# Tail of the expert phase: early piecewise load of the last group's residual sums, split semaphores for the final scatter-add turn, and the final cast shared between two engines

A Trainium2 kernel in raw Bass, reviewed for correctness before it was run.

## The reference

~~~python
import numpy as np
import jax
import jax.numpy as jnp
def _softmax(x, axis=-1):
    return jax.nn.softmax(x, axis=axis)
def _gelu(x):
    return jax.nn.gelu(x, approximate=True)
def _silu(x):
    return jax.nn.silu(x)
def _sigmoid(x):
    return jax.nn.sigmoid(x)
def _layernorm(x, axis=-1, eps=1e-05):
    m = jnp.mean(x, axis=axis, keepdims=True)
    v = jnp.var(x, axis=axis, keepdims=True)
    return (x - m) / jnp.sqrt(v + eps)
def _scatter_add(tgt, idx, src, axis=0):
    return tgt.at[idx].add(src)
def _segment_sum(src, seg, n):
    return jax.ops.segment_sum(src, seg, n)
kernel_name = 'mk_prb_d1_jaxref_r4_37ef63'
def setup_inputs(seed: int=0):
    np.random.seed(seed)
    _w = jnp.asarray
    def _L0_attn_setup():
        import jax, jax.numpy as jnp
        import numpy as np
        B, S, E, H = (4, 1024, 256, 16)
        D = E // H
        def _xavier(key, out_f, in_f):
            lim = float(np.sqrt(6.0 / (in_f + out_f)))
            return jax.random.uniform(key, (out_f, in_f), jnp.float32, -lim, lim)
        def _feature_map(t):
            return jax.nn.elu(t) + 1.0
        key = jax.random.key(seed)
        ks = jax.random.split(key, 9)
        x = jax.random.normal(ks[0], (B, S, E), jnp.float32)
        Wq = _xavier(ks[1], E, E)
        Wk = _xavier(ks[2], E, E)
        Wv = _xavier(ks[3], E, E)
        Wo = _xavier(ks[4], E, E)
        bq = jnp.zeros((E,), jnp.float32)
        bk = jnp.zeros((E,), jnp.float32)
        bv = jnp.zeros((E,), jnp.float32)
        bo = jnp.zeros((E,), jnp.float32)
        return {'x': x, 'Wq': Wq, 'bq': bq, 'Wk': Wk, 'bk': bk, 'Wv': Wv, 'bv': bv, 'Wo': Wo, 'bo': bo}
    _L0_attn_in = _L0_attn_setup()
    def _L0_ffn_setup():
        import jax, jax.numpy as jnp
        import numpy as np
        N, T, D = (4, 1024, 256)
        NUM_EXPERTS = 8
        EXPERT_CAP = 2.0
        MLP_RATIO = 4
        HIDDEN = MLP_RATIO * D
        key = jax.random.key(seed)
        k1, k2, k3, k4 = jax.random.split(key, 4)
        x = jax.random.normal(k1, (N, T, D), dtype=jnp.float32)
        gate_w = jax.random.truncated_normal(k2, -2.0, 2.0, (D, NUM_EXPERTS), dtype=jnp.float32) * 0.02
        w1 = jax.random.normal(k3, (NUM_EXPERTS, D, HIDDEN), dtype=jnp.float32) * 0.02
        w2 = jax.random.normal(k4, (NUM_EXPERTS, HIDDEN, D), dtype=jnp.float32) * 0.02
        return {'x': x, 'gate_w': gate_w, 'w1': w1, 'w2': w2}
    _L0_ffn_in = _L0_ffn_setup()
    _d = {'L0_attn_x': _L0_attn_in['x'], 'L0_attn_Wq': _L0_attn_in['Wq'], 'L0_attn_bq': _L0_attn_in['bq'], 'L0_attn_Wk': _L0_attn_in['Wk'], 'L0_attn_bk': _L0_attn_in['bk'], 'L0_attn_Wv': _L0_attn_in['Wv'], 'L0_attn_bv': _L0_attn_in['bv'], 'L0_attn_Wo': _L0_attn_in['Wo'], 'L0_attn_bo': _L0_attn_in['bo'], 'L0_ffn_gate_w': _L0_ffn_in['gate_w'], 'L0_ffn_w1': _L0_ffn_in['w1'], 'L0_ffn_w2': _L0_ffn_in['w2']}
    _x0 = _d['L0_attn_x']
    _d['L0_attn_x'] = jax.random.normal(jax.random.fold_in(jax.random.key(seed), 1), (16, 1024, 256), dtype=_x0.dtype)
    del _x0
    return _d
def reference(L0_attn_x, L0_attn_Wq, L0_attn_bq, L0_attn_Wk, L0_attn_bk, L0_attn_Wv, L0_attn_bv, L0_attn_Wo, L0_attn_bo, L0_ffn_gate_w, L0_ffn_w1, L0_ffn_w2):
    def _L0_attn_ref(x, Wq, bq, Wk, bk, Wv, bv, Wo, bo):
        import jax, jax.numpy as jnp
        import numpy as np
        B, S, E, H = (4, 1024, 256, 16)
        D = E // H
        def _xavier(key, out_f, in_f):
            lim = float(np.sqrt(6.0 / (in_f + out_f)))
            return jax.random.uniform(key, (out_f, in_f), jnp.float32, -lim, lim)
        def _feature_map(t):
            return jax.nn.elu(t) + 1.0
        b, s, _ = x.shape
        Q = (x @ Wq.T + bq).reshape(b, s, H, D)
        K = (x @ Wk.T + bk).reshape(b, s, H, D)
        V = (x @ Wv.T + bv).reshape(b, s, H, D)
        Q = _feature_map(Q)
        K = _feature_map(K)
        KV = jnp.einsum('bshd,bshe->bhde', K, V)
        K_sum = K.sum(axis=1)
        Z = 1.0 / (jnp.einsum('bshd,bhd->bsh', Q, K_sum) + 1e-06)
        out = jnp.einsum('bshd,bhde,bsh->bshe', Q, KV, Z)
        out = out.reshape(b, s, E)
        out = out @ Wo.T + bo
        return out
    def _L0_ffn_ref(x, gate_w, w1, w2):
        import jax, jax.numpy as jnp
        import numpy as np
        N, T, D = (4, 1024, 256)
        NUM_EXPERTS = 8
        EXPERT_CAP = 2.0
        MLP_RATIO = 4
        HIDDEN = MLP_RATIO * D
        x = x.astype(jnp.float32)
        n, t, d = x.shape
        k = int(EXPERT_CAP * t / NUM_EXPERTS)
        scores = jnp.einsum('ntd,de->nte', x, gate_w)
        probs = jax.nn.softmax(scores, axis=-1)
        probs = jnp.transpose(probs, (0, 2, 1))
        g, m = jax.lax.top_k(probs, k)
        xin = jax.vmap(lambda xb, mb: xb[mb])(x, m)
        h = jax.nn.gelu(jnp.einsum('nekd,edf->nekf', xin, w1))
        h = jnp.einsum('nekf,efd->nekd', h, w2)
        weighted = g[..., None] * h
        flat_idx = (m + jnp.arange(n, dtype=m.dtype)[:, None, None] * t).reshape(-1)
        out = jnp.zeros((n * t, d), dtype=jnp.float32).at[flat_idx].add(weighted.reshape(-1, d))
        out = out.reshape(n, t, d)
        return out.astype(jnp.bfloat16)
    x = L0_attn_x
    xn = _layernorm(x, axis=-1)
    x = x + _L0_attn_ref(xn, L0_attn_Wq, L0_attn_bq, L0_attn_Wk, L0_attn_bk, L0_attn_Wv, L0_attn_bv, L0_attn_Wo, L0_attn_bo) + _L0_ffn_ref(xn, L0_ffn_gate_w, L0_ffn_w1, L0_ffn_w2)
    return x
_drawn_inputs = setup_inputs
def setup_inputs(seed=0):
    import zlib
    import numpy as np
    out = dict(_drawn_inputs(seed))
    spreads = {'L0_attn_bq': (0.0, 0.8),
     'L0_attn_bk': (0.0, 0.8),
     'L0_attn_bv': (0.0, 0.1),
     'L0_attn_bo': (0.0, 0.1)}
    factors = {'L0_attn_Wq': 7.54, 'L0_attn_Wk': 4.179}
    for name, (base, spread) in spreads.items():
        noise = np.random.default_rng([zlib.crc32(name.encode()), seed]).standard_normal(out[name].shape)
        drawn = base * np.exp(spread * noise) if base else spread * noise
        out[name] = jnp.asarray(drawn.astype(out[name].dtype))
    for name, factor in factors.items():
        out[name] = (out[name] * factor).astype(out[name].dtype)
    return out
~~~

## The kernel before

This version passed the check below.

Parts that the change does not touch are left out, as marked.

~~~python
from contextlib import ExitStack
import concourse.bass as bass
from concourse import mybir
ALU = mybir.AluOpType
ACT = mybir.ActivationFunctionType
F32 = mybir.dt.float32
F16 = mybir.dt.float16
BF16 = mybir.dt.bfloat16
U32 = mybir.dt.uint32
I32 = mybir.dt.int32
AX = mybir.AxisListType
ds = bass.ds
P = 128
S = 1024
D = 256
E = 8
HID = 1024
CAP = 2 * S // E
HD = 16
NT = S // P
DC = D // P
HC = HID // P
HALF = NT // 2
XSCALE = 2.0 ** 11
EXP_MASK = 0x7F800000
TOP = 8
class Counts:
    def __init__(self):
        self.of = {}
    def add(self, sem, per, step, credit):
        self.of[sem.name] = (per, step, credit)
        return sem
# ... lines 33 to 35 left out
    def credit(self, sem):
        per, step, credit = self.of[sem.name]
        return credit * step
def held(eng, value):
    return value if isinstance(value, int) else eng.to_reg(value)
def block_program(nc, x, Wq, bq, Wk, bk, Wv, bv, Wo, bo, gate_w, w1, w2, out, table, mix, acc):
    NB = x.shape[0]
    NE = NB * E
    LAG = 2
    XR = 3
    QR = LAG + 1
    GB = 4
    NG = NB // GB
    NBODY = 4 * NG
    PIECE_NB = NB // 2
    PIECES = 32 // PIECE_NB
    ROUNDS = CAP // TOP
    TURNS = 3
    HEADS = D // HD
    QUAD = 32
# ... lines 56 to 61 left out
    INST = [(0, GB), (GB, 2 * GB), (2 * GB, NB)]
    PREP = INST[0][1]
# ... lines 64 to 70 left out
    with ExitStack() as whole:
        def sem(name):
            return whole.enter_context(nc.semaphore(name))
        counts = Counts()
        at, credit = counts.at, counts.credit
        def event(name, per=1, step=1, credit=0):
            return counts.add(sem(name), per, step, credit)
        def sb_in(ctx):
            return lambda name, shape, dt: ctx.enter_context(nc.sbuf_tensor(name, shape, dt))
        def ps_in(ctx):
            return lambda name, shape, dt=F32: ctx.enter_context(nc.psum_tensor(name, shape, dt))
# ... lines 82 to 194 left out
        def keep_places(dve, k):
            lanes = slice(0, 2 * rows_of(k))
            dve.wait_ge(taken, at(taken, k, ROUNDS - 1))
            nc.vector.tensor_scalar(topf[lanes, :], topu[lanes, :], rowoff[lanes, k:k + 1], None, ALU.add).then_inc(kept, 1)
        def turn_picks(pe, k, bank):
            lanes = 2 * rows_of(k)
# ... lines 201 to 219 left out
        def merge_halves(dve, k, bank):
# ... lines 221 to 234 left out
            v.tensor_tensor(wins, ranked[:, 0, :, 0:n], second[:, 0, :, :], ALU.max).then_inc(merge_step, 1)
            v.tensor_tensor(far, far, second[:, 1, :, :], ALU.add).then_inc(merge_step, 1)
            dve.wait_ge(merge_step, at(merge_step, k, 3))
            for dst, src in ((gains, wins), (picks, far)):
# ... lines 239 to 243 left out
        with ExitStack() as ctx:
# ... lines 245 to 387 left out
            def _(sp):
# ... lines 389 to 528 left out
                for h in range(2):
                    value = held(sp, at(row_out[h], NB - 1))
                    sp.wait_ge(consts, 1)
                    sp.wait_ge(row_out[h], value)
                    value = held(sp, at(mix_out[h], NB - 1))
                    sp.wait_ge(consts, 1)
                    sp.wait_ge(mix_out[h], value)
            @block.gpsimd
            def _(pool):
                g = nc.gpsimd
                for ev in (*row_out, *mix_out, *piece_done, xm_done, veps_done, rstd_done, *x_turned, kv_done, k_done, kv_used,
                           kv_out, gsub_done, q_proj, qraw_done, q_done, shifted, den, kv_turned, qz_done, mix_done,
                           gel_done, hlo_done, y_mm, y_done, wlo_done, *fin_out):
                    pool.sem_inc(ev, credit(ev))
                g.memset(bias_raw[:, :], 0.0).then_inc(consts, 1)
# ... lines 544 to 568 left out
                def norm(n):
                    value = held(pool, at(aggr_done, n))
                    pool.wait_ge(consts, 1)
                    pool.wait_ge(aggr_done, value)
                    g.tensor_scalar(veps[:, :], moments[:, :, 1], 1e-5, None, ALU.add).then_inc(veps_done, 1)
                    pool.wait_ge(veps_done, at(veps_done, n))
                    pool.wait_ge(rstd_done, at(rstd_done, n, -1))
# ... lines 576 to 589 left out
                def blocks_of(m):
# ... lines 591 to 593 left out
                    g.tensor_copy(kvs[:, :, :], kvring[:, ds(m % QR, 1), :, :].rearrange("p o c t -> p (o c) t")).then_inc(kvs_done, 1)
                    value = held(pool, at(kvs_done, m))
                    pool.wait_ge(consts, 1)
                    pool.wait_ge(kvs_done, value)
# ... lines 598 to 602 left out
                def add_bo(m, u):
                    pool.wait_ge(x2_in, at(x2_in, m))
                    tiles = x2ring[:, ds(m % 2, 1), 2 * u:2 * u + 2, :].rearrange("p o j d -> p (o j) d")
                    g.tensor_tensor(tiles, tiles, bo_all[:, :].unsqueeze(1).to_broadcast([P, 2, D]), ALU.add).then_inc(bo_done, 1)
                for n in range(NB):
                    for j in range(HALF, NT):
# ... lines 609 to 634 left out
            def _(act):
                a = nc.scalar
                act.wait_ge(wprep, at(wprep, 0, 8))
                for i, (src, dst) in enumerate(((pP[0], wq[:, 0, :, :]), (pP[1], wkv[:, 0, :, 0:D]), (pQ, wkv[:, 0, :, D:2 * D]))):
                    act.wait_ge(wturn, at(wturn, 0, i))
                    a.activation(dst, src[:, :].rearrange("p (c e) -> p c e", c=DC), ACT.Copy,
                                        scale=wsc[:, (0, 2, 2)[i]:(0, 2, 2)[i] + 1]).then_inc(whi, 1)
                a.activation(wg[:, 0, :, :], graw[:, :, :], ACT.Copy, scale=wsc[:, 1:2]).then_inc(whi, 1)
                act.wait_ge(wturn, at(wturn, 0, 3))
                a.activation(woT[:, :, :], pD[:, :].rearrange("p (c e) -> p c e", c=DC), ACT.Copy).then_inc(whi, 1)
                def high(n, j):
                    h, jj = divmod(j, HALF)
                    act.wait_ge(xm_done, at(xm_done, n, j))
                    if jj == 0:
                        act.wait_ge(row_out[h], at(row_out[h], n, -1))
                        for i in range(HALF):
                            act.wait_ge(x_turned[j + i], at(x_turned[j + i], n, -1))
                    a.activation(xhl[h][:, jj, 0, :, :].rearrange("p c t -> p (c t)"), xm[:, j % HALF, :], ACT.Copy,
                                            scale=rstd[:, j:j + 1]).then_inc(hi_done, 1)
                def keys(n, j):
# ... lines 655 to 658 left out
                    a.activation(kv1[:, j % 4, :, 0:P], pP[j % 2][:, :].rearrange("p (c t) -> p c t", c=2 * DC),
                                 ACT.Copy, scale=winv[:, 2:3]).then_inc(kv_done, 1)
                    act.wait_ge(kneg_done, at(kneg_done, n, j))
                    a.activation(ek[:, j % 2, :], ek[:, j % 2, :], ACT.Exp, scale=-1.0).then_inc(ek_done, 1)
# ... lines 663 to 673 left out
                def sums_out(n):
                    act.wait_ge(kv_used, at(kv_used, n, NT - 1))
                    a.activation(kvring[:, n % QR, :, :].rearrange("p c t -> p (c t)"), pKV[:, 0:DC * (P + 1)], ACT.Copy).then_inc(kv_out, 1)
                def shift(m):
                    act.wait_ge(den, at(den, m))
                    a.activation(dd[:, :], pE[:, 0:P], ACT.Identity, bias=eps[:, 0:1]).then_inc(shifted, 1)
                def blocks_out(m, alone=False):
                    act.wait_ge(kv_turned, at(kv_turned, m))
                    a.activation(kvT[:, :, :].rearrange("p c t -> p (c t)"), banks_kv[not alone][:, 0:DC * P], ACT.Copy).then_inc(kvT_done, 1)
                def folded_out(m, alone=False):
                    act.wait_ge(mo_mm, at(mo_mm, m))
                    a.activation(mo[:, :, :].rearrange("p c d -> p (c d)"), banks_mo[not alone][:, :], ACT.Copy).then_inc(mo_done, 1)
                act.wait_ge(consts, at(consts, 0, 9))
                act.wait_ge(rstd_done, at(rstd_done, 0))
# ... lines 688 to 730 left out
            def _(dve):
# ... lines 732 to 740 left out
                def moments_of(n):
                    value = held(dve, at(veps_done, n, -1))
                    dve.wait_ge(consts, 1)
                    dve.wait_ge(veps_done, value)
                    if not (isinstance(n, int) and n == 0):
                        value = held(dve, at(xm_done, n, -1))
                        dve.wait_ge(consts, 1)
                        dve.wait_ge(xm_done, value)
                    value = held(dve, at(stat_done, n))
                    dve.wait_ge(consts, 1)
                    dve.wait_ge(stat_done, value)
# ... lines 752 to 756 left out
                v.tensor_scalar(bqT_neg[:, :], bqT[:, :], -1.0, None, ALU.mult)
                v.tensor_scalar(bqT_one[:, :], bqT[:, :], 1.0, None, ALU.add)
                v.memset(eps[:, :], 1e-6)
                for col, src in ((0, wraw[:, 0, :, :]), (2, wraw[:, 1, :, :]), (3, wraw[:, 2, :, :])):
                    v.tensor_reduce(wmax[:, col:col + 1], src, AX.XY, ALU.max, apply_absolute_value=True)
                v.tensor_reduce(wmax[:, 1:2], graw[:, :, :], AX.XY, ALU.max, apply_absolute_value=True).then_inc(wprep, 1)
                v.tensor_reduce(wmax[:, 4:5], bias_raw[:, :], AX.X, ALU.max, apply_absolute_value=True).then_inc(wprep, 1)
                v.tensor_tensor(row01[:, :], ident[:, 0:1], ident[:, 1:2], ALU.add).then_inc(wprep, 1)
                v.memset(bias_lhs[:, :], XSCALE).then_inc(wprep, 1)
                dve.wait_ge(wfold, at(wfold, 0))
# ... lines 767 to 780 left out
                for i, (src, s, hi, lo) in enumerate((
# ... lines 782 to 784 left out
                        (None, 1, wg[:, 0, :, :], wg[:, 1, :, :]))):
                    full = graw[:, :, :] if src is None else src[:, :].rearrange("p (c e) -> p c e", c=DC)
                    dve.wait_ge(whi, at(whi, 0, i))
                    v.scalar_tensor_tensor(out=lo, in0=full, scalar=wsc[:, s:s + 1], in1=hi,
# ... lines 789 to 799 left out
                v.scalar_tensor_tensor(out=bias_rows[:, :], in0=bias_hi[:, :], scalar=ident[:, 0:1],
                                                in1=bias_tmp[:, :], op0=ALU.mult, op1=ALU.add).then_inc(wprep, 1)
                v.tensor_scalar(bias_lhs[:, :], bias_lhs[:, :], row01[:, 0:1], None, ALU.mult).then_inc(wprep, 1)
                def root_of(n):
                    if not (isinstance(n, int) and n == 0):
                        dve.wait_ge(lo_done, at(lo_done, n, -1))
                    dve.wait_ge(rpow_done, at(rpow_done, n))
# ... lines 807 to 822 left out
                def gate_probs(n, h):
                    dve.wait_ge(gexp_done, at(gexp_done, n, h))
                    v.tensor_reduce(gsum[:, h, :], gexp[:, h, :, :], AX.X, ALU.add).then_inc(gsum_done, 1)
                    dve.wait_ge(gsum_done, at(gsum_done, n, h))
                    v.reciprocal(grec[:, h, :], gsum[:, h, :]).then_inc(grec_done, 1)
# ... lines 828 to 838 left out
                def k_feature(n, j):
# ... lines 840 to 842 left out
                    v.scalar_tensor_tensor(
                        out=phik[:, j % 4, :].rearrange("p (c t) -> p c t", c=DC), in0=kv1[:, j % 4, 0:DC, 0:P], scalar=0.0,
                        in1=ek[:, j % 2, :].rearrange("p (c t) -> p c t", c=DC), op0=ALU.max, op1=ALU.add).then_inc(k_done, 1)
                def invert(m):
                    dve.wait_ge(shifted, at(shifted, m))
# ... lines 848 to 857 left out
                def divide(m, u, alone=False):
                    h, c = divmod(u, DC)
                    q = qring[:, ds(m % QR, 1), c, h * HALF * P:(h + 1) * HALF * P].rearrange("p o t -> p (o t)")
                    dve.wait_ge(bcast, at(bcast, m, u))
                    v.tensor_tensor(qz[h][:, c, :], q, banks_z[not alone][u][:, :], ALU.mult).then_inc(qz_done, 1)
                def add_x(m, u, alone=False):
                    dve.wait_ge(bo_done, at(bo_done, m, u))
                    dve.wait_ge(out_mm, at(out_mm, m, u))
                    tiles = x2ring[:, ds(m % 2, 1), 2 * u:2 * u + 2, :].rearrange("p o j d -> p (o j) d")
                    v.tensor_tensor(tiles, tiles, pair(banks_o[not alone][u]), ALU.add).then_inc(mix_done, 1)
                def piece(n, q):
                    i = q % 2
# ... lines 870 to 876 left out
                def offsets():
# ... lines 878 to 883 left out
                    for k in range(3):
                        v.tensor_scalar(rowpart[:, 0, k:k + 1], rowbit[:, k, 0:1], float(S // E), float(INST[k][0] * S), ALU.mult, ALU.add)
                        last = v.tensor_scalar(rowpart[:, 1, k:k + 1], rowbit[:, k, 1:2], float(S // 2 // rows_of(k)), None, ALU.mult)
                    last.then_inc(off_step, 1)
                    dve.wait_ge(off_step, at(off_step, 1))
                    v.tensor_tensor(rowoff[:, :], rowpart[:, 0, :], rowpart[:, 1, :], ALU.add).then_inc(off_step, 1)
                def fold_scales():
                    for i in range(2):
# ... lines 892 to 917 left out
                def body(n, s2, nxt):
                    m = n - LAG
                    for j in range(NT):
# ... lines 921 to 937 left out
                        if nxt:
                            for i in ((0, 1, 2), (3, 4, 5), (6, 7))[j] if j < 3 else ():
                                stats_of(n + 1, i)
                            if j == 3:
# ... lines 942 to 1006 left out
            def _(pe):
# ... lines 1008 to 1072 left out
                def reciprocals(m, u, alone=False):
                    h, c = divmod(u, DC)
                    bank = banks_z[not alone][u]
                    if u == 0:
                        pe.wait_ge(zsplit, at(zsplit, m, 3))
                    if u == 1 and not alone:
                        pe.wait_ge(mo_done, at(mo_done, m))
                    if u >= 2:
# ... lines 1081 to 1086 left out
                def output(m, u, alone=False):
                    h = u // 2
                    bank = pair(banks_o[not alone][u])
                    if u == 0:
                        pe.wait_ge(mo_done, at(mo_done, m))
                    if u % 2 == 0:
                        pe.wait_ge(qz_done, at(qz_done, m, 2 * h + 1))
                    if u == 1 and not alone:
                        pe.wait_ge(qz_done, at(qz_done, m, 2))
                    pe.wait_ge(mix_done, at(mix_done, m, u - 2))
# ... lines 1097 to 1101 left out
                def turn_kv(m, alone=False):
                    if not alone:
                        pe.wait_ge(mix_done, at(mix_done, m, -1))
                    for c in range(DC):
                        last = t.transpose(banks_kv[not alone][:, c * P:(c + 1) * P], kvm[:, c, :], ident[:, :])
                    last.then_inc(kv_turned, 1)
                def fold_o(m, alone=False):
                    pe.wait_ge(kvT_done, at(kvT_done, m))
                    for c in range(DC):
                        last = t.matmul(banks_mo[not alone][:, c * D:(c + 1) * D], kvT[:, c, :], woT[:, c, :], start=True, stop=True)
                    last.then_inc(mo_mm, 1)
                pe.wait_ge(wprep, at(wprep, 0, 18))
# ... lines 1114 to 1180 left out
                for u in range(4):
                    output(m + 1, u, True)
        with ExitStack() as ctx:
            sb, ps = sb_in(ctx), ps_in(ctx)
            w1s.append(sb("w1s1", [P, 2, DC, HID], F16))
            w2s.append(sb("w2s1", [P, 2, HC, D], F16))
            gel = sb("gel", [P, 2, 512], F32)
            hid = sb("hid", [P, 4, 2, 512], F16)
            yo = [sb(f"yo{i}", [P, 4, D], F32) for i in range(2)]
            fmix = sb("fmix", [P, 2, 2, D], F32)
            facc = sb("facc", [P, 2, 2, D], F32)
            fffn = sb("fffn", [P, 2, 2, D], BF16)
            lmix = sb("lmix", [P, GB * NT, D], F32)
            lacc = sb("lacc", [P, GB * NT, D], F32)
            lffn = sb("lffn", [P, 2, HALF, D], BF16)
            LP = 2 * GB
            pH = [ps(f"pH{i}", [P, 512]) for i in range(4)]
            pY = [ps(f"pY{i}", [P, 2, D]) for i in range(2)]
            pN = ps("pN", [P, 512])
            pR = ps("pR", [P, 512])
            h_mm = event("h_mm", per=HC)
            hhi_done = event("hhi_done", per=HC)
            y_half = event("y_half")
            added = [event(f"added{i}", step=64) for i in range(2)]
            fin_in = [event(f"fin_in{i}", step=32) for i in range(2)]
            fin_cast = event("fin_cast")
            fin_done = event("fin_done")
            lmix_in = event("lmix_in", step=16)
            lacc_in = [event(f"lacc_in{i}", step=16) for i in range(LP)]
            lcast = event("lcast")
            ldone = event("ldone")
            lout = [event(f"lout{i}", step=16) for i in range(LP)]
            LAST = 4 * NBODY - 1
            FIN0 = 16
            G1, G2 = GB, 2 * GB
            bodies = [(0, 1, False, False), (1, G1 - 1, False, False), (G1 - 1, G1, False, False), (G1, G1 + 1, True, False),
                      (G1 + 1, G2 - 1, True, False), (G2 - 1, G2, True, False), (G2, NBODY - 1, True, False),
                      (NBODY - 1, NBODY, True, True)]
            def top_turn(b, q):
                return (1, 4 * b + q) if b < G1 else (2, 4 * (b - G1) + q) if b < G2 else (0, 0)
            last_rows = [dram[(NG - 1) * GB * S:NG * GB * S, :].rearrange("(s p) d -> p s d", p=P)
                         for dram in (mix, acc, out.rearrange("n t d -> (n t) d"))]
            def piece_of(i):
                return slice(i * HALF, (i + 1) * HALF)
            def run_b(eng, body):
                for lo, hi, fin, last in bodies:
                    if hi - lo == 1:
                        body(lo, fin, last)
                    else:
                        with eng.Fori(lo, hi) as b:
                            body(b, fin, last)
            def fin_rows(dram, b, q):
                f = b * 4 + (q - FIN0)
                return dram[ds(f * (2 * P), 2 * P), :].rearrange("(s p) d -> p s d", p=P)
            out_rows = out.rearrange("n t d -> (n t) d")
            def first(b, q):
                return isinstance(b, int) and b == 0 and q < 2
            def parts_of(q, last):
                if last and q >= 2:
# ... lines 1240 to 1243 left out
            def _(sp):
                def turn(b, q):
                    i = q % 2
                    value = held(sp, at(rows_in[i], 2 * b, q // 2))
                    sp.wait_ge(consts, 1)
                    sp.wait_ge(rows_in[i], value)
                    if not (isinstance(b, int) and b == 0 and q < 2):
                        value = held(sp, at(h_mm, 4 * b, HC * (q - 2) + HC - 1))
                        sp.wait_ge(consts, 1)
                        sp.wait_ge(h_mm, value)
                    turn_rows(sp, i)
                def load_part(load, r):
                    value = held(sp, at(wlo_done, load, r - 4))
                    sp.wait_ge(consts, 1)
                    sp.wait_ge(wlo_done, value)
                    sp.dma_start(staged(r), part_src(load % E, r)).then_inc(part_in[r], 16)
                def load_sums(b, q):
                    i = q % 2
                    if q == 0:
                        for par in range(2):
                            value = held(sp, at(added[par], 2 * b, -1))
                            sp.wait_ge(consts, 1)
                            sp.wait_ge(added[par], value)
                    value = held(sp, at(fin_out[i], 2 * b, q // 2 - FIN0 // 2 - 1))
                    sp.wait_ge(consts, 1)
                    sp.wait_ge(fin_out[i], value)
                    sp.dma_start(fmix[:, i, :, :], fin_rows(mix, b, q)).then_inc(fin_in[i], 16)
                    sp.dma_start(facc[:, i, :, :], fin_rows(acc, b, q)).then_inc(fin_in[i], 16)
                def body(b, fin, last):
                    for q in range(4):
                        ahead, parts = parts_of(q, last)
                        if not (last and q == 3):
                            turn(b, q + 1)
                        for r in parts:
                            load_part(2 * b + ahead, r)
                        if fin:
                            load_sums(b, q)
                        if last and q == 0:
                            sp.dma_start(lmix[:, :, :], last_rows[0]).then_inc(lmix_in, 16)
                run_b(sp, body)
                for i in range(LP):
                    if i % (LP // 2) == 0:
                        sp.wait_ge(added[2 * i // LP], at(added[2 * i // LP], LAST // 2))
                    sp.dma_start(lacc[:, piece_of(i), :], last_rows[1][:, piece_of(i), :]).then_inc(lacc_in[i], 16)
                for i in range(2):
                    if NG > 1:
                        sp.wait_ge(fin_out[i], at(fin_out[i], 8 * (NG - 1) - 1))
                for i in range(LP):
                    sp.wait_ge(lout[i], at(lout[i], 0))
            @block.gpsimd
            def _(pool):
                g = nc.gpsimd
                def body(b, fin, last):
                    for q in range(4):
                        i = q % 2
                        if not first(b, q):
                            pool.wait_ge(added[i], at(added[i], 2 * b, q // 2 - 1))
                        if not (last and q >= 2):
                            pool.wait_ge(xT_in[i], at(xT_in[i], 2 * b, q // 2))
                            if q == 2 and isinstance(b, int) and b + 1 in (G1, G2):
                                pool.wait_ge(picks_done, at(picks_done, (b + 1) // GB))
                            gather(pool, b, q + 2)
                        value = held(pool, at(y_done, 4 * b, 2 * q + 1))
                        pool.wait_ge(consts, 1)
                        pool.wait_ge(y_done, value)
                        for s in range(4):
                            g.indirect_dma_start(
                                acc, bass.IndirectOffsetOnAxis(ap=idx[q][:, s:s + 1], axis=0), yo[i][:, s, :], None,
                                compute_op=ALU.add).then_inc(added[i], 16)
                run_b(pool, body)
                for par in range(2):
                    pool.wait_ge(added[par], at(added[par], LAST // 2))
            @block.scalar
            def _(act):
                a = nc.scalar
                def hidden(b, q, hc):
                    c = cur[(q // 2) % 2]
                    k = HC * q + hc
                    act.wait_ge(h_mm, at(h_mm, 4 * b, k))
                    act.wait_ge(hlo_done, at(hlo_done, 4 * b, k - 2))
                    a.activation(gel[:, hc % 2, :], pH[hc % 4][:, :], ACT.Gelu_apprx_tanh, scale=c[:, 0:1]).then_inc(gel_done, 1)
                    act.wait_ge(gel_done, at(gel_done, 4 * b, k))
                    act.wait_ge(y_mm, at(y_mm, 4 * b, k - 4))
                    a.activation(hid[:, hc % 4, 0, :], gel[:, hc % 2, :], ACT.Copy, scale=c[:, 1:2]).then_inc(hhi_done, 1)
                def store(b, q):
                    i = q % 2
                    act.wait_ge(fin_done, at(fin_done, 4 * b, q - FIN0))
                    act.dma_start(fin_rows(out_rows, b, q), fmix[:, i, :, :]).then_inc(fin_out[i], 16)
                def store_last(i):
                    act.wait_ge(ldone, at(ldone, i))
                    act.dma_start(last_rows[2][:, piece_of(i), :], lmix[:, piece_of(i), :]).then_inc(lout[i], 16)
                hidden(0, 0, 0)
                hidden(0, 0, 1)
                def body(b, fin, last):
                    for q in range(4):
                        more = not (last and q == 3)
                        ahead, parts = parts_of(q, last)
                        for hc in range(2, HC):
                            hidden(b, q, hc)
                            if parts and hc in (3, 6):
                                r = parts[hc // 6]
                                if hc == 3 and r == 0:
                                    act.wait_ge(y_mm, at(y_mm, 4 * b, HC * q - 1))
                                weight_high(act, 2 * b + ahead, r, ahead % 2)
                        if more:
                            hidden(b, q + 1, 0)
                            hidden(b, q + 1, 1)
                        if fin:
                            store(b, q)
                run_b(act, body)
                for i in range(LP):
                    store_last(i)
            @block.vector
            def _(dve):
                v = nc.vector
                def hidden_low(b, q, hc):
                    k = HC * q + hc
                    dve.wait_ge(hhi_done, at(hhi_done, 4 * b, k))
                    v.scalar_tensor_tensor(out=hid[:, hc % 4, 1, :], in0=gel[:, hc % 2, :],
                                                       scalar=cur[(q // 2) % 2][:, 1:2], in1=hid[:, hc % 4, 0, :],
                                                       op0=ALU.mult, op1=ALU.subtract).then_inc(hlo_done, 1)
                def weigh(b, q):
                    i = q % 2
                    if not first(b, q):
                        dve.wait_ge(added[i], at(added[i], 2 * b, q // 2 - 1))
                    for s in range(4):
                        if s == 0:
                            dve.wait_ge(y_half, at(y_half, 4 * b, q))
                        if s == 2:
                            dve.wait_ge(y_mm, at(y_mm, 4 * b, HC * q + HC - 1))
                        last = v.tensor_scalar(yo[i][:, s, :], pY[s // 2][:, s % 2, :], gains[:, ds((b * 4 + q) * 4 + s, 1)],
                                               cur[(q // 2) % 2][:, 4:5], ALU.mult, ALU.mult)
                        if s % 2 == 1:
                            last.then_inc(y_done, 1)
                def finish(b, q):
                    i = q % 2
                    dve.wait_ge(fin_in[i], at(fin_in[i], 2 * b, q // 2 - FIN0 // 2))
                    v.tensor_copy(fffn[:, i, :, :], facc[:, i, :, :]).then_inc(fin_cast, 1)
                    dve.wait_ge(fin_cast, at(fin_cast, 4 * b, q - FIN0))
                    v.tensor_tensor(fmix[:, i, :, :], fmix[:, i, :, :], fffn[:, i, :, :], ALU.add).then_inc(fin_done, 1)
                def finish_last(i):
                    if i == 0:
                        dve.wait_ge(lmix_in, at(lmix_in, 0))
                    dve.wait_ge(lacc_in[i], at(lacc_in[i], 0))
                    v.tensor_copy(lffn[:, i % 2, :, :], lacc[:, piece_of(i), :]).then_inc(lcast, 1)
                    dve.wait_ge(lcast, at(lcast, i))
                    v.tensor_tensor(lmix[:, piece_of(i), :], lmix[:, piece_of(i), :], lffn[:, i % 2, :, :], ALU.add).then_inc(ldone, 1)
                hidden_low(0, 0, 0)
                hidden_low(0, 0, 1)
                def top_slot(b, q, part):
                    k, turn = top_turn(b, q)
                    if k > 0:
                        if turn == 0 and part == 4:
                            dve.wait_ge(p_turned, at(p_turned, k))
                            dve.wait_ge(taken, at(taken, k - 1, ROUNDS - 1))
                            v.tensor_copy(rows[0:2 * rows_of(k), :], pN[0:2 * rows_of(k), :]).then_inc(rows_done, 1)
                        if 0 < turn < 12:
                            top_part(dve, k, turn - 1, part)
                        if turn == 12 and part == 0:
                            keep_places(dve, k)
                        if turn == 12 and part == 6:
                            keep_ranked(dve, k, pN)
                        if turn == 13 and part == 4:
                            merge_halves(dve, k, pR)
                def body(b, fin, last):
                    for q in range(4):
                        ahead, parts = parts_of(q, last)
                        if parts and parts[0] == 0:
                            dve.wait_ge(y_done, at(y_done, 4 * b, 2 * q - 1))
                            fetch_scales(dve, 2 * b + ahead, ahead % 2)
                        for hc in range(2, HC):
                            hidden_low(b, q, hc)
                            if parts and hc in (3, 6):
                                weight_low(dve, 2 * b + ahead, parts[hc // 6], ahead % 2)
                            top_slot(b, q, hc - 2)
                        if not (last and q == 3):
                            hidden_low(b, q + 1, 0)
                        top_slot(b, q, 6)
                        if fin:
                            finish(b, q)
                        if q == 0 and b in (G1, G2):
                            dve.wait_ge(picks_done, at(picks_done, b // GB))
                        weigh(b, q)
                        if not (last and q == 3):
                            hidden_low(b, q + 1, 1)
                            top_slot(b, q, 7)
                            top_slot(b, q, 8)
                        else:
                            for i in range(LP // 2 - 1):
                                finish_last(i)
                for b in range(NBODY):
                    body(b, b >= GB, b == NBODY - 1)
                for i in range(LP // 2 - 1, LP):
                    finish_last(i)
            @block.tensor
            def _(pe):
                t = nc.tensor
                terms = [(0, 0), (0, 1), (1, 0)]
                def product1(b, q, hc):
                    i, w = q % 2, w1s[(q // 2) % 2]
                    if hc == 0:
                        pe.wait_ge(xT_in[i], at(xT_in[i], 2 * b, q // 2))
                        if q % 2 == 0:
                            pe.wait_ge(wlo_done, at(wlo_done, 2 * b, 4 * (q // 2) + 1))
                    pe.wait_ge(gel_done, at(gel_done, 4 * b, HC * q + hc - 4))
                    for k, (ad, aw) in enumerate(terms):
                        for c in range(DC):
                            last = t.matmul(pH[hc % 4][:, :], w[:, aw, c, hc * P:(hc + 1) * P], xgT[i][:, ad, c, :],
                                            start=k == 0 and c == 0, stop=k == 2 and c == DC - 1)
                    last.then_inc(h_mm, 1)
                def product2(b, q, hc):
                    w = w2s[(q // 2) % 2]
                    if hc == 0 and q % 2 == 0:
                        pe.wait_ge(wlo_done, at(wlo_done, 2 * b, 4 * (q // 2) + 3))
                    pe.wait_ge(hlo_done, at(hlo_done, 4 * b, HC * q + hc))
                    for s in range(4):
                        if hc == 0 and s % 2 == 0:
                            pe.wait_ge(y_done, at(y_done, 4 * b, 2 * (q - 1) + s // 2))
                        for k, (ad, aw) in enumerate(terms):
                            last = t.matmul(pY[s // 2][:, s % 2, :], hid[:, hc % 4, ad, s * P:(s + 1) * P], w[:, aw, hc, :],
# ... lines 1464 to 1469 left out
                product1(0, 0, 1)
                def body(b, fin, last):
                    for q in range(4):
                        more = not (last and q == 3)
                        for hc in range(2, HC):
                            product1(b, q, hc)
                            product2(b, q, hc - 2)
                            k, turn = top_turn(b, q) if isinstance(b, int) else (0, 0)
                            if k > 0:
                                if turn == 0 and hc == 4:
# ... lines 1480 to 1491 left out
def kernel(L0_attn_x, L0_attn_Wq, L0_attn_bq, L0_attn_Wk, L0_attn_bk, L0_attn_Wv, L0_attn_bv, L0_attn_Wo, L0_attn_bo,
# ... lines 1493 to 1498 left out
    for name, a in [("x", L0_attn_x), ("Wq", L0_attn_Wq), ("bq", L0_attn_bq), ("Wk", L0_attn_Wk), ("bk", L0_attn_bk),
# ... lines 1500 to 1503 left out
        args.append(nc.dram_tensor(f"in_{name}", a.shape, F32, kind="ExternalInput").ap())
    shape = tuple(arrays["in_x"].shape)
    tokens = shape[0] * shape[1]
    out = nc.dram_tensor("out_0", shape, F32, kind="ExternalOutput").ap()
    table = nc.dram_tensor("table", (tokens, 2 * D), F16).ap()
    mix = nc.dram_tensor("mix", (tokens, D), F32).ap()
    acc = nc.dram_tensor("acc", (tokens, D), F32).ap()
# ... lines 1511 to 1514 left out
~~~

## The change

The change shortens the tail after the last expert turn. The residual rows of the last batch group are loaded in eight pieces during body `G1 - 1` instead of once in the last body. The last scatter-add turn is split in two, so that each half starts when its half of `yo` is ready and releases its own readback pieces of `acc`. The final bf16 casts alternate between VectorE (even pieces) and ScalarE (odd pieces), and the last ordinary `finish` moves behind `weigh` so that the last scatter starts sooner.

~~~diff
--- before.py
+++ after.py
@@ -1204,11 +1204,12 @@
             added = [event(f"added{i}", step=64) for i in range(2)]
             fin_in = [event(f"fin_in{i}", step=32) for i in range(2)]
             fin_cast = event("fin_cast")
             fin_done = event("fin_done")
-            lmix_in = event("lmix_in", step=16)
+            lmix_in = event("lmix_in", per=LP, step=16)
+            added_end = [event(f"added_end{i}", step=32) for i in range(2)]
             lacc_in = [event(f"lacc_in{i}", step=16) for i in range(LP)]
-            lcast = event("lcast")
+            lcast = [event(f"lcast{i}") for i in range(2)]
             ldone = event("ldone")
             lout = [event(f"lout{i}", step=16) for i in range(LP)]
             LAST = 4 * NBODY - 1
             FIN0 = 16
@@ -1277,14 +1278,17 @@
                         for r in parts:
                             load_part(2 * b + ahead, r)
                         if fin:
                             load_sums(b, q)
-                        if last and q == 0:
-                            sp.dma_start(lmix[:, :, :], last_rows[0]).then_inc(lmix_in, 16)
+                        if isinstance(b, int) and b == G1 - 1:
+                            for i in (2 * q, 2 * q + 1):
+                                sp.dma_start(lmix[:, piece_of(i), :], last_rows[0][:, piece_of(i), :]).then_inc(lmix_in, 16)
                 run_b(sp, body)
                 for i in range(LP):
-                    if i % (LP // 2) == 0:
-                        sp.wait_ge(added[2 * i // LP], at(added[2 * i // LP], LAST // 2))
+                    if i == 0:
+                        sp.wait_ge(added[0], at(added[0], LAST // 2))
+                    if i >= LP // 2 and i % 2 == 0:
+                        sp.wait_ge(added_end[i // 2 - 2], at(added_end[i // 2 - 2], 0))
                     sp.dma_start(lacc[:, piece_of(i), :], last_rows[1][:, piece_of(i), :]).then_inc(lacc_in[i], 16)
                 for i in range(2):
                     if NG > 1:
                         sp.wait_ge(fin_out[i], at(fin_out[i], 8 * (NG - 1) - 1))
@@ -1302,18 +1306,22 @@
                             pool.wait_ge(xT_in[i], at(xT_in[i], 2 * b, q // 2))
                             if q == 2 and isinstance(b, int) and b + 1 in (G1, G2):
                                 pool.wait_ge(picks_done, at(picks_done, (b + 1) // GB))
                             gather(pool, b, q + 2)
-                        value = held(pool, at(y_done, 4 * b, 2 * q + 1))
-                        pool.wait_ge(consts, 1)
-                        pool.wait_ge(y_done, value)
+                        if not (last and q == 3):
+                            value = held(pool, at(y_done, 4 * b, 2 * q + 1))
+                            pool.wait_ge(consts, 1)
+                            pool.wait_ge(y_done, value)
                         for s in range(4):
+                            if last and q == 3 and s % 2 == 0:
+                                pool.wait_ge(y_done, at(y_done, 4 * b, 2 * q + s // 2))
                             g.indirect_dma_start(
                                 acc, bass.IndirectOffsetOnAxis(ap=idx[q][:, s:s + 1], axis=0), yo[i][:, s, :], None,
-                                compute_op=ALU.add).then_inc(added[i], 16)
+                                compute_op=ALU.add).then_inc(added_end[s // 2] if last and q == 3 else added[i], 16)
                 run_b(pool, body)
                 for par in range(2):
-                    pool.wait_ge(added[par], at(added[par], LAST // 2))
+                    pool.wait_ge(added[par], at(added[par], LAST // 2 - par))
+                    pool.wait_ge(added_end[par], at(added_end[par], 0))
             @block.scalar
             def _(act):
                 a = nc.scalar
                 def hidden(b, q, hc):
@@ -1328,8 +1336,13 @@
                 def store(b, q):
                     i = q % 2
                     act.wait_ge(fin_done, at(fin_done, 4 * b, q - FIN0))
                     act.dma_start(fin_rows(out_rows, b, q), fmix[:, i, :, :]).then_inc(fin_out[i], 16)
+                def cast_last(i):
+                    act.wait_ge(lacc_in[i], at(lacc_in[i], 0))
+                    if i >= 2:
+                        act.wait_ge(ldone, at(ldone, i - 2))
+                    a.activation(lffn[:, i % 2, :, :], lacc[:, piece_of(i), :], ACT.Copy).then_inc(lcast[1], 1)
                 def store_last(i):
                     act.wait_ge(ldone, at(ldone, i))
                     act.dma_start(last_rows[2][:, piece_of(i), :], lmix[:, piece_of(i), :]).then_inc(lout[i], 16)
                 hidden(0, 0, 0)
@@ -1351,8 +1364,10 @@
                         if fin:
                             store(b, q)
                 run_b(act, body)
                 for i in range(LP):
+                    if i % 2 == 0:
+                        cast_last(i + 1)
                     store_last(i)
             @block.vector
             def _(dve):
                 v = nc.vector
@@ -1382,12 +1397,15 @@
                     dve.wait_ge(fin_cast, at(fin_cast, 4 * b, q - FIN0))
                     v.tensor_tensor(fmix[:, i, :, :], fmix[:, i, :, :], fffn[:, i, :, :], ALU.add).then_inc(fin_done, 1)
                 def finish_last(i):
                     if i == 0:
-                        dve.wait_ge(lmix_in, at(lmix_in, 0))
-                    dve.wait_ge(lacc_in[i], at(lacc_in[i], 0))
-                    v.tensor_copy(lffn[:, i % 2, :, :], lacc[:, piece_of(i), :]).then_inc(lcast, 1)
-                    dve.wait_ge(lcast, at(lcast, i))
+                        dve.wait_ge(lmix_in, at(lmix_in, 0, LP - 1))
+                    if i % 2 == 0:
+                        dve.wait_ge(lacc_in[i], at(lacc_in[i], 0))
+                        if i > 0:
+                            dve.wait_ge(ldone, at(ldone, i - 2))
+                        v.tensor_copy(lffn[:, 0, :, :], lacc[:, piece_of(i), :]).then_inc(lcast[0], 1)
+                    dve.wait_ge(lcast[i % 2], at(lcast[i % 2], i // 2))
                     v.tensor_tensor(lmix[:, piece_of(i), :], lmix[:, piece_of(i), :], lffn[:, i % 2, :, :], ALU.add).then_inc(ldone, 1)
                 hidden_low(0, 0, 0)
                 hidden_low(0, 0, 1)
                 def top_slot(b, q, part):
@@ -1418,9 +1436,9 @@
                             top_slot(b, q, hc - 2)
                         if not (last and q == 3):
                             hidden_low(b, q + 1, 0)
                         top_slot(b, q, 6)
-                        if fin:
+                        if fin and not (last and q == 3):
                             finish(b, q)
                         if q == 0 and b in (G1, G2):
                             dve.wait_ge(picks_done, at(picks_done, b // GB))
                         weigh(b, q)
@@ -1428,8 +1446,9 @@
                             hidden_low(b, q + 1, 1)
                             top_slot(b, q, 7)
                             top_slot(b, q, 8)
                         else:
+                            finish(b, q)
                             for i in range(LP // 2 - 1):
                                 finish_last(i)
                 for b in range(NBODY):
                     body(b, b >= GB, b == NBODY - 1)
~~~

## The check

The check is the build for the chip, then a run in the instruction-level simulator with its race detector on. The run must end, and the outputs must be finite and agree with the reference within bounds. The ways it can end:

A. it passes
B. a data race: two accesses to the same memory (SBUF, PSUM or DRAM) that nothing orders, a PSUM bank conflict among them
C. a semaphore race: a wait that different increments can meet, or an increment or clear that is not ordered with a wait and can change what the wait sees
D. deadlock or hang: instructions wait on each other for ever, whether the build finds the cycle, the simulator stops, or the run times out
E. NaN or inf turns up in an output or on the way
F. wrong values: finite, but they differ from the reference by more than the check allows
G. a read of memory that was never written or still holds another tile's data, or an access out of bounds
H. the build refuses the kernel: no space, an operand or instruction that the hardware rules do not allow, or a check of the builder such as low-precision accumulation
I. the chip stops the program with an error

## The review, before the run

Numbers used: NB = 16, GB = 4, NG = 4, NBODY = 16, G1 = 4, LP = 8, LAST = 63.

**`added` and `added_end`.** Even turns are 32 × 4 × 16 = 2048 on `added[0]`. SP's wait at index 31 is 32 × 64 = 2048. Odd turns now give `added[1]` only 31 × 64 = 1984, because the last turn goes to `added_end`. Pool's closing wait `at(added[par], LAST // 2 - par)` asks for 2048 and 1984. The largest index anyone else asks of `added[1]` is 30 (`weigh` and Pool's own check at b = 15, q = 3), so nobody waits for the missing turn. Each `added_end` gets two DMAs of 16, and its wait is the full 32.

**Readback of `acc`.** SP's tail readback no longer waits on `added[1]` directly. Before its last turn Pool executes `pool.wait_ge(added[i], at(added[i], 2 * b, q // 2 - 1))`, index 30. So `added_end[0]` reaching 32 also implies all earlier odd turns. Pieces 4 and 5 follow `added_end[0]`, and pieces 6 and 7 follow `added_end[1]`.

**Place of least trust.** Pieces 4 and 5 are batch 14 and pieces 6 and 7 are batch 15. The split is sound only if columns s = 0, 1 of the last turn hold batch 14 and s = 2, 3 hold batch 15. The writes to `picks` in `merge_halves` are left out. A turn is 512 rows of one expert and CAP is 256, so it covers two batches of two columns each. Parity must separate batch pairs, since neighbouring scatters inside a body, which are of opposite parity, were never ordered and the old tail released pieces 0–3 on `added[0]` alone. An expert/batch/chunk column order gives exactly the required split. An interleave of chunk before batch inside a pair would break it.

**`yo` to the last scatter.** `weigh` increments `y_done` after s = 1 and after s = 3, which are indices 2q and 2q + 1. Pool waits for `2 * q + s // 2` at s = 0 and s = 2. Each scatter therefore reads finished columns.

**`lmix`.** Body 3 is a single-trip entry of `bodies`, so `b` is a Python int there and the loads are emitted once. Four q with two pieces each give 8 × 16 = 128, and `at(lmix_in, 0, LP - 1)` waits for all of it. SP waited for every `mix_out` at the end of the first phase, so `mix` is complete. In the code shown nothing else in this phase uses `lmix`; the top-k helpers that still run are defined outside the phase scopes.

**`lffn`.** Half 0 is written and read by VectorE, with `ldone` at i − 2 before rewriting. Half 1 is written by ScalarE after `ldone` at i − 2, which is the add that last read it. `lcast[0]` and `lcast[1]` each have one producer and four increments, and waits at i // 2 = 0..3. The split removes the ambiguity that one shared counter would have had.

**Deadlock.** ScalarE runs `store(15, 3)`, cast 1, stores 0 and 1, cast 3, and so on. VectorE runs `weigh`, `finish(15, 3)`, then the pieces in order. `store(15, 3)` needs `fin_done` index 47, which comes before any `finish_last`. Add 1 needs cast 1, and cast 3 needs add 1. Add 0 needs only VectorE's own cast and the loads. SP's readback needs scatters that depend on `weigh`, never on `store(15, 3)` or the stores of `store_last`. There is no cycle.

**`finish` moved.** The `else` branch runs exactly for last and q = 3, where `fin` is true. `fin_cast` and `fin_done` keep their order and count of 48.

**Operands and numerics.** `ACT.Copy` from fp32 SBUF to bf16 SBUF on `[P, 4, 256]` is legal. The Trainium skill's page "ScalarE: Activation LUTs" says copy is in every table set. The bf16 rounding step and the fp32 add remain. No PSUM tile gains a new reader. The change adds three semaphores and no buffer.

Chances: A 89, B 4, C 1, D 2, E 0.5, F 2, G 0.5, H 1, I 0.

Forecast: A

## The result

The version passed the check. It also gave the right result on a Trainium2 chip.

## An earlier try

An earlier version of this change failed with a data race:

~~~text
RaceCondition: Single-core race (core 0)
WRITE(lffn) without proper synchronization with prior op READ(lffn) which is DVE instruction #2392, but this WRITE is only synchronized with DVE instructions through #2391.
Prior Instruction I-17303 : DVE TensorTensor wait:S[lcast0]>=1 out=[dt.float32@lmix_set:[[8192, 128], [1, 1024]]] in=[dt.float32@lmix_set:[[8192, 128], [1, 1024]], dt.bfloat16@lffn_set:[[2048, 128], [1, 1024]]] op=AluOpType.add  update:S[ldone]++1
Current Instruction I-17307 : DVE TensorCopy wait:S[lacc_in2]>=16 out=[dt.bfloat16@lffn_set:[[2048, 128], [1, 1024]]] in=[dt.float32@lacc_set+2048:[[8192, 128], [1, 1024]]]  update:S[lcast0]++1
~~~

From that version to this one:

~~~diff
--- before.py
+++ after.py
@@ -1395,18 +1395,20 @@
                     dve.wait_ge(fin_in[i], at(fin_in[i], 2 * b, q // 2 - FIN0 // 2))
                     v.tensor_copy(fffn[:, i, :, :], facc[:, i, :, :]).then_inc(fin_cast, 1)
                     dve.wait_ge(fin_cast, at(fin_cast, 4 * b, q - FIN0))
                     v.tensor_tensor(fmix[:, i, :, :], fmix[:, i, :, :], fffn[:, i, :, :], ALU.add).then_inc(fin_done, 1)
                 def finish_last(i):
                     if i == 0:
                         dve.wait_ge(lmix_in, at(lmix_in, 0, LP - 1))
                     if i % 2 == 0:
                         dve.wait_ge(lacc_in[i], at(lacc_in[i], 0))
+                        if i > 0:
+                            dve.wait_ge(ldone, at(ldone, i - 2))
                         v.tensor_copy(lffn[:, 0, :, :], lacc[:, piece_of(i), :]).then_inc(lcast[0], 1)
                     dve.wait_ge(lcast[i % 2], at(lcast[i % 2], i // 2))
                     v.tensor_tensor(lmix[:, piece_of(i), :], lmix[:, piece_of(i), :], lffn[:, i % 2, :, :], ALU.add).then_inc(ldone, 1)
                 hidden_low(0, 0, 0)
                 hidden_low(0, 0, 1)
                 def top_slot(b, q, part):
                     k, turn = top_turn(b, q)
                     if k > 0:
                         if turn == 0 and part == 4:
~~~

## Which parts matter

Each of these was run through the same check:

- the change without its part at lines 1281 to 1286 (from `if last and q == 0:`) of the kernel before: deadlocked ("DeadlockException: Deadlock detected! / simulate(): machine quiescent with 5 timeline(s) still parked — deadlock: /   core 0 I-11621: parked on SemWait { wait: SyncWait { sync_type: semaphore, id: 202, ant_name: Some("added1"), wait_mode: sem_ge_imm, wait_value: Some(2048), wait_reg: None }, receive_overhead_ns: 0 }")

## Why

**`lffn` half 0.** This is the place the earlier try decides. In the old tail VectorE made every cast, and the add of piece 1 waited on `lcast` for VectorE's own cast 1. That cast came after add 0 in VectorE's order, so the wait also covered add 0 before cast 2 rewrote half 0.

Moving the odd casts to ScalarE removed that cover. `cast_last(1)` waits only for `lacc_in[1]`, so its `lcast[1]` increment says nothing about add 0.

The earlier try had no wait in its place, and the detector reported cast 2 (wait `lacc_in2`) against add 0 (wait `lcast0>=1`). VectorE was synchronized "only ... through #2391", one instruction short of the reader, #2392. The added lines `if i > 0:` and `dve.wait_ge(ldone, at(ldone, i - 2))` close this. Cast 2 needs `ldone` at 1 (add 0), cast 4 needs 3 (adds 0 to 2), and cast 6 needs 5.

**`lffn` half 1.** ScalarE writes it and VectorE reads it. `act.wait_ge(ldone, at(ldone, i - 2))` holds cast 3 until add 1 is done. In the other direction, `lcast[1]` has only ScalarE as a producer, so its count names one cast. A single counter fed by both engines could be satisfied by the wrong cast (not run).

**`added[1]` totals.** The last turn now increments `added_end`, so `added[1]` ends at 31 × 64 = 1984. Pool's closing wait uses `LAST // 2 - par`, which is index 30, or 1984. SP's readback no longer waits on `added[1]`.

The run with SP's part left out shows the slip. The old SP loop waits at i = 4 for `added[1]` at index 31, which is 2048, and the tool prints exactly "added1" and "wait_value: Some(2048)". That wait stands in SP's code after `run_b`. Pool's last scatters also come at the end of its own `run_b`, and the waits of that last turn are on `y_done` and an earlier `added` count. They do not wait for SP's parked instruction. No cycle is needed: the total simply never reaches 2048.

The same reversal would leave `lmix_in` at 16 against VectorE's wait for 128. The message shown does not mention it. By the code, it too would park.

**`lmix_in`.** Body 3 is the single-trip entry `(G1 - 1, G1, ...)`, so `isinstance(b, int)` holds on SP and four q of two pieces give 8 × 16 = 128. A guard on a body inside one of this kernel's `Fori` loops would never be true, and VectorE's first `finish_last` would wait for ever (not run).

**`yo` and `acc`.** Each half of the last scatter waits for its own `y_done` increment, at `2 * q + s // 2`. `added_end[0]` and `added_end[1]` each reach 32 and release pieces 4, 5 and pieces 6, 7. Earlier odd turns are covered because Pool waits for `added[1]` at 1984 before issuing the last turn.

**What is not settled.** The early release of pieces 4 and 5 needs columns s = 2, 3 of the last turn to add to no row of those pieces (batch 14), because `added_end[0]` counts only s = 0, 1. The lines that place the rows are left out. The pass and the right chip result agree with that layout, but no run isolates it. The partial run reverted the `lmix` pieces and the `acc` waits together, so it does not test them separately. The moved `finish` and the split `y_done` wait were not run alone.

## On a chip

This version gave the right result on a Trainium2 chip, but a correct run does not prove that the `acc` readback cannot overtake a scatter under other timing. The Trainium skill's page "DMA: Bandwidth & Descriptors" says that two DMAs are ordered only by waiting for the first one's completion semaphore, so `added_end`, together with the earlier waits on `added`, has to cover every add to the rows of the pieces it releases. The left-out index layout decides that.

## The review in hindsight

The forecast was right. The step that carried it on the place which had really failed was "Half 0 is written and read by VectorE, with `ldone` at i − 2 before rewriting": the earlier try raced for want of exactly that wait. The step "31 × 64 = 1984", with Pool's closing wait read as 1984, names the total that `added[1]` could reach, short of the 2048 that the old SP wait asked for in the partial run.

The runs show no step of the review to be wrong, but its reasoning had a gap. The review gave its least trust to the row layout of the last scatter, and passed over `lffn` half 0 in one sentence. It did not say why the wait had become necessary: the old cover ran through VectorE's own odd casts, and the change moved those to ScalarE. The two `finish_last` versions in the diff show this.

## What to carry to other kernels

When work moves from one engine to another, list the orderings that the old same-engine waits gave by the way, and find a new wait or an explicit drain for each; a buffer written and read by one engine can still need one, as the `lffn` race showed. When increments move to a new semaphore, recompute the old one's final total and check every wait that asked for it, on every engine. A wait one step above the total parks for ever without any cycle.
